# Two-layer graph network: neighbour-mean MLP, then segmented attention over edges

A Trainium2 kernel in raw Bass, and a series of changes to it. Each change is traced through the code, then its result is given.

The kernel runs 98 groups of 512 nodes and 49 groups of 512 edges through loops over four slots, with separate instruction streams for SP, Pool, Act, DVE and PE. First `table_d` is zero-filled by Act, edge attributes are summed per destination by a DVE scan, and Pool scatters the means into `table_d`. The node loop loads `x` and the aggregated rows, runs an MLP with layer norms, and stores `x1` back to `table_d` and a default result to `out`. The edge stage gathers source and destination rows, computes attention with a running maximum and scans, and scatters normalised rows into `out`. Ordering between the streams comes from semaphores: one count per stage, per-slot DMA counts that grow with each slot use, and loaded tables such as `need_zeroed` and `need_scattered` that tell how many earlier groups a step depends on.

## The inputs

The reference program's inputs, by name, type and shape:

~~~text
x: float32 [50000, 128]
src: int32 [25000]
dst: int32 [25000]
edge_attr_128: float32 [25000, 128]
L0_gnn_W1: float32 [256, 256]
L0_gnn_b1: float32 [256]
L0_gnn_W2: float32 [256, 128]
L0_gnn_b2: float32 [128]
L1_gnn_qkv_w: float32 [384, 128]
L1_gnn_qkv_b: float32 [384]
L1_gnn_out_w: float32 [128, 128]
L1_gnn_out_b: float32 [128]
~~~

## The kernel

This version passes the check below. Parts that the changes do not touch are left out, as marked.

~~~python
from contextlib import ExitStack
import concourse.bass as bass
from concourse import mybir
F32 = mybir.dt.float32
BF16 = mybir.dt.bfloat16
I32 = mybir.dt.int32
ALU = mybir.AluOpType
ACT = mybir.ActivationFunctionType
P = 128
NODES = 50000
EDGES = 25000
TILES = 4
GROUP = TILES * P
NG = -(-NODES // GROUP)
EG = -(-EDGES // GROUP)
EPAD = EG * GROUP
ET = EPAD // P
EROW = EPAD // P
HID = 256
HEADS = 8
HD = P // HEADS
EPS = 1e-5
FAR = 1.0e30
PAD_NODE = NODES
SKIP = 65536.0
ZROWS = -(-NODES // (EG * P))
ZSTEP = P * ZROWS
def build(nc, x, attr, dst_tile, next_tile, src_tile, dst_row, prev_row, first_dst, last_dst, w1, b1, w2, b2, qkv_wT, qkv_b, out_wT,
          out_b, ident_c, head_sum_c, head_pick_c, out):
    table_d = nc.dram_tensor("table_scratch", (NODES, P), F32).ap()
    same_d = nc.dram_tensor("same_scratch", (EPAD,), BF16).ap()
    reset_d = nc.dram_tensor("reset_scratch", (EPAD,), BF16).ap()
    rcount_d = nc.dram_tensor("rcount_scratch", (EPAD,), F32).ap()
    bias_d = nc.dram_tensor("bias_scratch", (6, P), BF16).ap()
    ctx = ExitStack()
    with ctx:
        def sb(name, shape, dt=F32):
            return ctx.enter_context(nc.sbuf_tensor(name, shape, dt))
        def sem(name):
            return ctx.enter_context(nc.semaphore(name))
        ident = sb("ident", [P, P])
        head_sum = sb("head_sum", [P, P])
        head_pick = sb("head_pick", [P, HEADS])
        w1_sb = sb("w1_sb", [P, 2, HID])
        w2_sb = sb("w2_sb", [P, 2, P])
        qkvw_sb = sb("qkvw_sb", [P, 3 * P])
        outw_sb = sb("outw_sb", [P, P])
        b1_sb = sb("b1_sb", [P, 2])
# ... lines 49 to 90 left out
        def lend(tensor, n, cols, dt=F32, parts=P):
            flat = tensor[:, :, :, :].rearrange("p a b c -> p (a b c)")[0:parts, n * EROW:n * EROW + cols]
            return flat if dt == F32 else flat.bitcast(dt)
        cur_r, prev_r = lend(hT, 0, EROW, I32), lend(hT, 1, EROW, I32)
        cur_rf, prev_rf, same_r = (lend(hT, n, EROW) for n in (2, 3, 4))
        edge_no_i = lend(hT, 5, EROW, I32)
        edge_no, first_r, start_r, count_r = (lend(hT, n, EROW) for n in (6, 7, 8, 9))
        rcount_r = lend(x1, 0, EROW)
        dst_i, next_i = lend(x1, 1, EROW, I32), lend(x1, 2, EROW, I32)
        dst_f, next_f, inner_f, scatter_f = (lend(x1, n, EROW) for n in (3, 4, 5, 6))
        first_i, first_f, first_c = lend(x1, 7, EG, I32, NG), lend(x1, 8, EG, parts=NG), lend(x1, 9, EG, parts=NG)
        edge_end_i, edge_end = lend(o2, 0, 1, I32), lend(o2, 1, 1)
        last_i, last_f = lend(o2, 2, 1, I32, EG), lend(o2, 3, 1, parts=EG)
        base_i, base_f, base_c = lend(o2, 4, NG, I32, EG), lend(o2, 5, NG, parts=EG), lend(o2, 6, NG, parts=EG)
        zbase_i, zbase_f, zbase_c = lend(o2, 7, EG, I32, EG), lend(o2, 8, EG, parts=EG), lend(o2, 9, EG, parts=EG)
        same_bf = sb("same_bf", [P, EROW], BF16)
        reset_bf = sb("reset_bf", [P, EROW], BF16)
        rcount_l = xn[0:ET // 2, 0, 0:2, :]
        src_idx = sb("src_idx", [P, 4, TILES], I32)
        out_idx = sb("out_idx", [P, 4, TILES], I32)
        xs = attr_sb
        reset_sb = same_sb
        xsT, xdT = xT, aT
        qT, qk, keep, drop = hT[:, 0, 0, :], hT[:, 0, 1, :], hT[:, 1, 0, :], hT[:, 1, 1, :]
        den, acc = sumT[:, 0:2, :], sumT[:, 2:4, :]
        attn, attnT = x1[:, 0, :, :], x1[:, 1, :, :].rearrange("p j f -> p (j f)")
        rise, decay = (x1[:, n, :, :].rearrange("p j f -> p (j f)") for n in (2, 3))
        prob, pv = sb("prob", [P, GROUP]), sb("pv", [P, GROUP])
        mx = sb("mx", [P, 4, GROUP + 1])
        rden = sb("rden", [P, TILES, HEADS])
        z3, o3 = xn, an
        xd = sb("xd", [P, 2, GROUP])
        st3 = sb("st3", [P, TILES, 6])
        mv3 = sb("mv3", [P, 4, TILES, 2])
        sd3 = sb("sd3", [P, 4, TILES])
        rs3 = sb("rs3", [P, 4, TILES])
        nb3 = sb("nb3", [P, 4, TILES])
        banks = [ctx.enter_context(nc.psum_tensor(f"bank{i}", [P, GROUP], F32)) for i in range(8)]
        names = """weights_in rows_in tiles_in attr_tail_in zeroed gate_act bias_out bias_in masks_out rcount_out rcount_in
            consts_set zeros_set iota_done gate_sp gate_dve setup_v setup_t setup_c gate
            a_T a_scan a_back a_mean
            n_T n_evac n_h n_relu n_y n_z n_stats n_aggr n_sd n_rs n_x1 n_z2 n_stats2 n_aggr2 n_sd2 n_rs2 n_nb2 n_out needs_made
            e_idx e_idx2 e_xd e_T e_evac e_q e_k e_v e_qT e_qk e_s e_mx e_keep e_drop e_rise e_decay e_prob e_pv e_den e_acc
            e_back e_rden e_attn e_attnT e_attnTs e_o e_z e_stats e_aggr e_sd e_rs e_nb e_out e_carry scattered stored needs_in""".split()
        s = {n: sem(n) for n in names}
        attr_in = [sem(f"attr_in{k}") for k in range(4)]
        zero_out = [sem(f"zero_out{k}") for k in range(4)]
        dst_in = [sem(f"dst_in{k}") for k in range(4)]
        same_in = [sem(f"same_in{k}") for k in range(4)]
        mean_out = [sem(f"mean_out{k}") for k in range(4)]
        node_in = [sem(f"node_in{k}") for k in range(4)]
        x1_out = [sem(f"x1_out{k}") for k in range(4)]
        o2_out = [sem(f"o2_out{k}") for k in range(4)]
        reset_in = [sem(f"reset_in{k}") for k in range(4)]
        gathered = [sem(f"gathered{k}") for k in range(4)]
        o3_out = [sem(f"o3_out{k}") for k in range(4)]
        def steps(eng, total, lag, body, begin=0):
            first = -(-(4 + lag) // 4) * 4
            last = (total - 1) // 4 * 4
            for g in range(begin, first):
                body(g, g % 4, g // 4)
            with eng.Fori(first // 4, last // 4) as i:
                for k in range(4):
                    body(i * 4 + k, k, i)
            for g in range(last, total + lag):
                body(g, g % 4, g // 4)
        def inside(g, total):
            return not isinstance(g, int) or 0 <= g < total
        def wait(eng, semaphore, value):
            if not isinstance(value, int) or value > 0:
                eng.wait_ge(semaphore, value)
        def slot_count(g, k, per, back=0):
            if isinstance(g, int):
                return ((g - k) // 4 + 1 - back) * per
            return (g - k) * (per // 4) + (1 - back) * per
        def node_base(g):
            return min(g * GROUP, NODES - GROUP) if isinstance(g, int) else g * GROUP
        def node_rows(t, g):
            return t[bass.ds(node_base(g), GROUP), :].rearrange("(p j) f -> p j f", j=TILES)
        def stand(eng, gate):
            eng.sem_inc(s[gate], 1)
        def all_uses(semaphores, total, per):
            return [(semaphores[k], slot_count((total - 1 - k) // 4 * 4 + k, k, per)) for k in range(4)]
        block = ctx.enter_context(nc.Block())
        @block.sync
        def _(sp):
            for t, src in ((cur_r, dst_row), (prev_r, prev_row)):
                sp.dma_start(t, src).then_inc(s["rows_in"], 16)
            for t, src in ((dst_i, dst_tile), (next_i, next_tile), (src_i[:, :], src_tile)):
                sp.dma_start(t, src).then_inc(s["tiles_in"], 16)
            sp.dma_start(first_i, first_dst.to_broadcast((NG, EG))).then_inc(s["needs_in"], 16)
            sp.dma_start(last_i, last_dst).then_inc(s["needs_in"], 16)
            for t, src in (
# ... lines 184 to 213 left out
            def edge_load(g, k, _=None):
                if not isinstance(g, int) or g < EG - 1:
                    wait(sp, s["a_T"], g - 3)
                    stand(sp, "gate_sp")
                    sp.dma_start(attr_sb[:, k, :, :],
                                 attr[bass.ds(g * GROUP, GROUP), :].rearrange("(j p) f -> p j f", p=P))\
                        .then_inc(attr_in[k], 16)
                if inside(g, EG):
                    wait(sp, s["a_scan"], g - 3)
                    stand(sp, "gate_sp")
                    sp.dma_start(same_sb[:, k, :],
                                 same_d[bass.ds(g * GROUP, GROUP)].unsqueeze(0).to_broadcast((P, GROUP)))\
                        .then_inc(same_in[k], 16)
            steps(sp, EG, 0, edge_load)
            sp.wait_ge(s["a_scan"], EG)
            def reset_load(g, k, _=None):
                if inside(g, EG):
                    wait(sp, s["e_keep"], g - 3)
                    stand(sp, "gate_sp")
                    sp.dma_start(reset_sb[:, k, :],
                                 reset_d[bass.ds(g * GROUP, GROUP)].unsqueeze(0).to_broadcast((P, GROUP)))\
                        .then_inc(reset_in[k], 16)
            for g in range(4):
                reset_load(g, g)
            sp.wait_ge(s["needs_made"], 1)
            def node_io(g, k, _=None):
                if inside(g, NG):
                    need = sp.value_load(need_scattered[:, bass.ds(g, 1)], min_val=1, max_val=EG)
                    wait(sp, s["n_T"], g - 3)
                    wait(sp, s["n_z"], g - 3)
                    stand(sp, "gate_sp")
                    sp.dma_start(xn[:, k, :, :], node_rows(x, g)).then_inc(node_in[k], 16)
                    sp.wait_ge(s["scattered"], need)
                    stand(sp, "gate_sp")
                    sp.dma_start(an[:, k, :, :], node_rows(table_d, g)).then_inc(node_in[k], 16)
                h, m = g - 5, (k - 5) % 4
                if inside(h, NG):
                    sp.wait_ge(s["n_x1"], h + 1)
                    if isinstance(h, int) and h == NG - 2:
                        sp.wait_ge(s["n_T"], NG)
                    if isinstance(h, int) and h == NG - 1:
                        sp.wait_ge(x1_out[(m - 1) % 4], slot_count(h - 1, (m - 1) % 4, 16))
                    stand(sp, "gate_sp")
                    sp.dma_start(node_rows(table_d, h), x1[:, m, :, :]).then_inc(x1_out[m], 16)
                h, m = g - 7, (k - 7) % 4
                if inside(h, NG):
                    sp.wait_ge(x1_out[m], slot_count(h, m, 16))
                    sp.sem_inc(s["stored"], 1)
                h, m = g - 8, k
                if inside(h, NG):
                    sp.wait_ge(s["n_out"], h + 1)
                    if isinstance(h, int) and h == NG - 1:
                        sp.wait_ge(o2_out[(m - 1) % 4], slot_count(h - 1, (m - 1) % 4, 16))
                    stand(sp, "gate_sp")
                    sp.dma_start(node_rows(out, h), o2[:, m, :, :]).then_inc(o2_out[m], 16)
            steps(sp, NG, 8, node_io)
            steps(sp, EG, 0, reset_load, begin=4)
        @block.gpsimd
        def _(pool):
            nc.gpsimd.iota(edge_no_i, pattern=[[1, EROW]], base=0, channel_multiplier=EROW)\
                .then_inc(s["iota_done"], 1)
            nc.gpsimd.iota(edge_end_i, pattern=[[0, 1]], base=GROUP, channel_multiplier=GROUP)\
                .then_inc(s["iota_done"], 1)
            nc.gpsimd.iota(base_i, pattern=[[GROUP, NG]], base=0, channel_multiplier=0).then_inc(s["iota_done"], 1)
            nc.gpsimd.iota(zbase_i, pattern=[[ZSTEP, EG]], base=0, channel_multiplier=0).then_inc(s["iota_done"], 1)
            def scatter(target, index, source, done):
                for j in range(TILES):
                    pool.indirect_dma_start(
                        out=target, out_offset=bass.IndirectOffsetOnAxis(ap=index[:, j:j + 1], axis=0),
                        in_=source(j), in_offset=None, bounds_check=NODES - 1, oob_is_err=False,
                    ).then_inc(done, 16)
            def gather(source, index, target, done):
                for j in range(TILES):
                    pool.indirect_dma_start(
                        out=target(j), out_offset=None, in_=source,
                        in_offset=bass.IndirectOffsetOnAxis(ap=index[:, j:j + 1], axis=0),
                        bounds_check=NODES - 1, oob_is_err=False,
                    ).then_inc(done, 16)
            pool.wait_ge(s["setup_v"], 20)
            pool.wait_ge(s["needs_made"], 1)
            for g in range(EG + 2):
                k, m = g % 4, (g - 2) % 4
                if g < EG:
                    pool.wait_ge(s["a_mean"], g + 1)
                    pool.wait_ge(s["zeroed"], pool.value_load(need_zeroed[:, g:g + 1], min_val=1, max_val=EG))
                    stand(pool, "gate")
                    scatter(table_d, scatter_i[:, g * TILES:(g + 1) * TILES], lambda j: rows[:, g, j, :], mean_out[k])
                if g >= 2:
                    pool.wait_ge(mean_out[m], slot_count(g - 2, m, 64))
                    pool.sem_inc(s["scattered"], 1)
            for g in range(EG):
                pool.wait_ge(s["stored"], pool.value_load(need_stored[:, g:g + 1], min_val=1, max_val=NG))
                wait(pool, dst_in[g % 4], slot_count(g, g % 4, 64, 1))
                stand(pool, "gate")
                gather(table_d, gather_i[:, g * TILES:(g + 1) * TILES], lambda j: rows[:, g, j, :], dst_in[g % 4])
            for semaphore, count in all_uses(x1_out, NG, 16):
                pool.wait_ge(semaphore, count)
            stand(pool, "gate")
            def layer1_rows(g, k, _=None):
                if inside(g, EG):
                    wait(pool, s["e_T"], g - 3)
                    wait(pool, gathered[k], slot_count(g, k, 64, 1))
                    stand(pool, "gate")
                    nc.gpsimd.tensor_copy(src_idx[:, k, :], src_i[:, bass.ds(g * TILES, TILES)])\
                        .then_inc(s["e_idx"], 1)
                    pool.wait_ge(s["e_idx"], g + 1)
                    stand(pool, "gate")
                    gather(table_d, src_idx[:, k, :], lambda j: xs[:, k, j, :], gathered[k])
                h = g - 8
                if inside(h, EG):
                    if isinstance(h, int) and h == 0:
                        for semaphore, count in all_uses(o2_out, NG, 16):
                            pool.wait_ge(semaphore, count)
                    wait(pool, o3_out[k], slot_count(h, k, 64, 1))
                    stand(pool, "gate")
                    nc.gpsimd.tensor_copy(out_idx[:, k, :], scatter_i[:, bass.ds(h * TILES, TILES)])\
                        .then_inc(s["e_idx2"], 1)
                    pool.wait_ge(s["e_idx2"], h + 1)
                    pool.wait_ge(s["e_out"], h + 1)
                    stand(pool, "gate")
                    scatter(out, out_idx[:, k, :], lambda j: o3[:, k, j, :], o3_out[k])
            steps(pool, EG, 8, layer1_rows)
            for semaphore, count in all_uses(o3_out, EG, 64):
                pool.wait_ge(semaphore, count)
        @block.scalar
        def _(act):
            act.wait_ge(s["zeros_set"], 1)
            def zero_fill(g, k, _=None):
                if inside(g, EG):
                    if isinstance(g, int) and g == EG - 1:
                        act.wait_ge(zero_out[(k - 1) % 4], slot_count(g - 1, (k - 1) % 4, 16))
                    base = min(g * ZSTEP, NODES - ZSTEP) if isinstance(g, int) else g * ZSTEP
                    act.dma_start(table_d[bass.ds(base, ZSTEP), :].rearrange("(p a b) f -> p a (b f)", p=P, b=4),
                                  zeros[:, :].unsqueeze(1).to_broadcast((P, ZROWS // 4, 4 * P)))\
                        .then_inc(zero_out[k], 16)
                h, m = g - 3, (k - 3) % 4
                if inside(h, EG):
                    act.wait_ge(zero_out[m], slot_count(h, m, 16))
                    act.sem_inc(s["zeroed"], 1)
            steps(act, EG, 3, zero_fill)
            def node_act(g, k, _=None):
                if inside(g, NG):
                    act.wait_ge(s["n_T"], g + 1)
                    wait(act, s["n_h"], g - 1)
                    nc.scalar.activation(xT[:, k % 2, :], banks[0][:, :], ACT.Copy)
                    nc.scalar.activation(aT[:, k % 2, :], banks[1][:, :], ACT.Copy).then_inc(s["n_evac"], 1)
                h, m = g - 1, (k - 1) % 4
                if inside(h, NG):
                    act.wait_ge(s["n_h"], h + 1)
                    wait(act, s["n_y"], h - 1)
                    for c in range(2):
                        i = nc.scalar.activation(hT[:, m % 2, c, :], banks[2 + 2 * (m % 2) + c][:, :], ACT.Relu,
                                                 bias=b1_sb[:, c:c + 1])
                    i.then_inc(s["n_relu"], 1)
                h, m = g - 3, (k - 3) % 4
                if inside(h, NG):
                    act.wait_ge(s["n_aggr"], h + 1)
                    nc.scalar.activation(sd1[:, m, :], mv1[:, m, :, 1], ACT.Sqrt, bias=eps[:, :])\
                        .then_inc(s["n_sd"], 1)
                h, m = g - 5, (k - 5) % 4
                if inside(h, NG):
                    act.wait_ge(s["n_aggr2"], h + 1)
                    nc.scalar.activation(sd2[:, m, :], mv2[:, m, :, 1], ACT.Sqrt, bias=eps[:, :])\
                        .then_inc(s["n_sd2"], 1)
                h, m = g - 6, (k - 6) % 4
                if inside(h, NG):
                    act.wait_ge(s["n_nb2"], h + 1)
                    for j in range(TILES):
                        i = nc.scalar.activation(o2[:, m, j, :], o2[:, m, j, :], ACT.Identity,
                                                 bias=nb2[:, m, j:j + 1], scale=rs2[:, m, j:j + 1])
                    i.then_inc(s["n_out"], 1)
# ... lines 385 to 388 left out
            def row_copy(h, m):
                if inside(h, EG):
                    act.wait_ge(dst_in[m], slot_count(h, m, 64))
                    wait(act, s["e_T"], h - 1)
                    nc.scalar.activation(xd[:, m % 2, :],
                                         rows[:, bass.ds(h, 1), :, :].rearrange("p g j f -> p (g j f)"), ACT.Copy)\
                        .then_inc(s["e_xd"], 1)
            row_copy(0, 0)
            def edge_act(g, k, q):
# ... lines 398 to 401 left out
                    act.activation(sd3[:, 0:len(four), :], mv3[:, 0:len(four), :, 1], ACT.Sqrt, bias=eps[:, :])\
                        .then_inc(s["e_sd"], 1)
                if inside(g, EG):
                    act.wait_ge(s["e_T"], g + 1)
                    wait(act, s["e_v"], g - 1)
                    nc.scalar.activation(xsT[:, k % 2, :], banks[0][:, :], ACT.Copy)
                    nc.scalar.activation(xdT[:, k % 2, :], banks[1][:, :], ACT.Copy).then_inc(s["e_evac"], 1)
                h = g - 2
                if inside(h, EG):
                    act.wait_ge(s["e_attnT"], h + 1)
                    wait(act, s["e_o"], h)
                    nc.scalar.activation(attnT, banks[6][:, :], ACT.Copy).then_inc(s["e_attnTs"], 1)
                h = g - 1
                if inside(h, EG):
                    act.wait_ge(s["e_q"], h + 1)
                    wait(act, s["e_qk"], h)
                    nc.scalar.activation(qT, banks[2][:, :], ACT.Identity, bias=qkvb_sb[:, 0:1])\
                        .then_inc(s["e_qT"], 1)
                h, m = g - 6, (k - 6) % 4
                if inside(h, EG):
                    act.wait_ge(s["e_nb"], q if k >= 2 else q - 1)
                    wait(act, o3_out[m], slot_count(h, m, 64, 1))
                    for j in range(TILES):
                        i = nc.scalar.activation(o3[:, m, j, :], z3[:, m, j, :], ACT.Identity,
                                                 bias=nb3[:, m, j:j + 1], scale=rs3[:, m, j:j + 1])
                    i.then_inc(s["e_out"], 1)
                h = g - 1
                if inside(h, EG):
                    act.wait_ge(s["e_drop"], h + 1)
                    wait(act, s["e_acc"], h)
                    nc.scalar.activation(decay, drop, ACT.Exp).then_inc(s["e_decay"], 1)
                    act.wait_ge(s["e_rise"], h + 1)
                    nc.scalar.activation(prob[:, :], rise, ACT.Exp).then_inc(s["e_prob"], 1)
                row_copy(g + 1, (k + 1) % 4)
            steps(act, EG, 6, edge_act)
        @block.vector
        def _(dve):
            V = nc.vector
            done = [0, 0]
            def then(ins):
                done[0] += 1
                ins.then_inc(s["setup_v"], 1)
                dve.wait_ge(s["setup_v"], done[0])
            def thenc(ins):
                done[1] += 1
                ins.then_inc(s["setup_c"], 1)
                dve.wait_ge(s["setup_c"], done[1])
            V.memset(zeros[:, :], 0.0).then_inc(s["zeros_set"], 1)
            V.memset(attr_tail[:, :, :], 0.0).then_inc(s["zeros_set"], 1)
            V.memset(ones3[:, :], 1.0)
# ... lines 452 to 505 left out
            def sums(g, k, _=None):
                if inside(g, EG):
                    dve.wait_ge(s["a_T"], g + 1)
                    dve.wait_ge(same_in[k], slot_count(g, k, 16))
                    wait(dve, s["a_back"], g - 3)
                    wait(dve, s["a_scan"], g)
                    start = 0.0 if isinstance(g, int) and g == 0 else sumT[:, (k - 1) % 4, GROUP - 1:GROUP]
                    V.tensor_tensor_scan(sumT[:, k, :], same_sb[:, k, :], banks[k % 2][:, :], start,
                                         ALU.mult, ALU.add).then_inc(s["a_scan"], 1)
                h, m = g - 1, (k - 1) % 4
                if inside(h, EG):
                    dve.wait_ge(s["a_back"], h + 1)
                    for j in range(TILES):
                        i = V.tensor_scalar(rows[:, bass.ds(h, 1), j, :].rearrange("p g f -> p (g f)"),
                                            banks[2 + m % 2][:, j * P:(j + 1) * P],
                                            rcount_t[:, bass.ds(h * TILES + j, 1)], None, ALU.mult)
                    i.then_inc(s["a_mean"], 1)
            steps(dve, EG, 1, sums)
            def norm_stats(z, stats, mv, stats_done, mv_done, h):
                for j in range(TILES):
                    i = V.bn_stats(stats[:, j, :], z[:, j, :])
                i.then_inc(stats_done, 1)
                dve.wait_ge(stats_done, h + 1)
                stand(dve, "gate_dve")
                for j in range(TILES):
                    i = V.bn_aggr(mv[:, j, :], stats[:, j, :])
                i.then_inc(mv_done, 1)
            def node_dve(g, k, _=None):
                h, m = g - 2, (k - 2) % 4
                if inside(h, NG):
                    dve.wait_ge(s["n_y"], h + 1)
                    wait(dve, x1_out[m], slot_count(h, m, 16, 1))
                    V.tensor_tensor(x1[:, m, :, :].rearrange("p j f -> p (j f)"), banks[6 + m % 2][:, :],
                                    xn[:, m, :, :].rearrange("p j f -> p (j f)"), ALU.add).then_inc(s["n_z"], 1)
# ... lines 540 to 551 left out
                if inside(h, NG):
                    dve.wait_ge(s["n_x1"], h + 1)
                    wait(dve, o2_out[m], slot_count(h, m, 16, 1))
                    V.tensor_tensor(o2[:, m, :, :], x1[:, m, :, :],
                                    outb_bc[:, :].unsqueeze(1).to_broadcast((P, TILES, P)), ALU.add)\
# ... lines 557 to 567 left out
            def edge_dve(g, k, q):
# ... lines 569 to 578 left out
                if inside(h, EG):
# ... lines 580 to 584 left out
                    V.tensor_tensor(attn[:, :, :].rearrange("p j (h d) -> p (j h) d", d=HD),
                                    banks[6][:, :].rearrange("p (a d) -> p a d", d=HD),
                                    rden[:, :, :].rearrange("p j h -> p (j h)").unsqueeze(2)
                                    .to_broadcast((P, TILES * HEADS, HD)), ALU.mult).then_inc(s["e_attn"], 1)
                h, m = g - 1, (k - 1) % 4
                if inside(h, EG):
                    dve.wait_ge(s["e_qT"], h + 1)
                    dve.wait_ge(s["e_k"], h + 1)
                    wait(dve, s["e_s"], h)
                    V.scalar_tensor_tensor(qk, banks[3][:, :], qkvb_sb[:, 1:2], qT, ALU.add, ALU.mult)\
                        .then_inc(s["e_qk"], 1)
                h, m = g - 2, (k - 2) % 4
                if inside(h, EG):
# ... lines 598 to 605 left out
                if inside(h, EG):
                    dve.wait_ge(s["e_s"], h + 1)
                    dve.wait_ge(reset_in[m], slot_count(h, m, 16))
                    wait(dve, s["e_carry"], h)
                    V.tensor_tensor_scan(mx[:, m, 1:GROUP + 1], reset_sb[:, m, :], banks[5][:, :],
                                         mx[:, m, 0:1], ALU.min, ALU.max).then_inc(s["e_mx"], 1)
                    dve.wait_ge(s["e_mx"], h + 1)
                    V.tensor_copy(mx[:, (m + 1) % 4, 0:1], mx[:, m, GROUP:GROUP + 1]).then_inc(s["e_carry"], 1)
                    V.tensor_tensor(keep, mx[:, m, 0:GROUP], reset_sb[:, m, :], ALU.min)\
                        .then_inc(s["e_keep"], 1)
                    dve.wait_ge(s["e_keep"], h + 1)
                    wait(dve, s["e_decay"], h)
                    V.tensor_tensor(drop, keep, mx[:, m, 1:GROUP + 1], ALU.subtract)\
                        .then_inc(s["e_drop"], 1)
                    wait(dve, s["e_prob"], h)
                    V.tensor_tensor(rise, banks[5][:, :], mx[:, m, 1:GROUP + 1], ALU.subtract)\
                        .then_inc(s["e_rise"], 1)
                h, m = g - 1, (k - 1) % 4
                if inside(h, EG):
                    first = isinstance(h, int) and h == 0
                    dve.wait_ge(s["e_prob"], h + 1)
                    dve.wait_ge(s["e_v"], h + 1)
                    V.scalar_tensor_tensor(pv[:, :], banks[4][:, :], qkvb_sb[:, 2:3], prob[:, :], ALU.add, ALU.mult)\
                        .then_inc(s["e_pv"], 1)
                    dve.wait_ge(s["e_decay"], h + 1)
                    wait(dve, s["e_den"], h)
                    wait(dve, s["e_back"], h - 1)
                    V.tensor_tensor_scan(den[:, m % 2, :], decay, prob[:, :],
                                         0.0 if first else den[:, (m + 1) % 2, GROUP - 1:GROUP],
                                         ALU.mult, ALU.add).then_inc(s["e_den"], 1)
                    dve.wait_ge(s["e_pv"], h + 1)
                    wait(dve, s["e_acc"], h)
                    V.tensor_tensor_scan(acc[:, m % 2, :], decay, pv[:, :],
                                         0.0 if first else acc[:, (m + 1) % 2, GROUP - 1:GROUP],
                                         ALU.mult, ALU.add).then_inc(s["e_acc"], 1)
            steps(dve, EG, 6, edge_dve)
        @block.tensor
        def _(pe):
            T = nc.tensor
# ... lines 645 to 661 left out
            def edge_sums(g, k, _=None):
                if inside(g, EG):
                    last = isinstance(g, int) and g == EG - 1
                    if not last:
                        pe.wait_ge(attr_in[k], slot_count(g, k, 16))
                    wait(pe, s["a_scan"], g - 1)
                    for j in range(TILES):
                        src = attr_tail[:, j, :] if last else attr_sb[:, k, j, :]
                        i = T.transpose(banks[k % 2][:, j * P:(j + 1) * P], src, ident[:, :])
                    i.then_inc(s["a_T"], 1)
                h, m = g - 1, (k - 1) % 4
                if inside(h, EG):
                    pe.wait_ge(s["a_scan"], h + 1)
                    wait(pe, s["a_mean"], h - 1)
                    for j in range(TILES):
                        i = T.transpose(banks[2 + m % 2][:, j * P:(j + 1) * P], sumT[:, m, j * P:(j + 1) * P],
                                        ident[:, :])
                    i.then_inc(s["a_back"], 1)
            steps(pe, EG, 1, edge_sums)
            pe.wait_ge(s["a_mean"], EG)
            pe.wait_ge(s["setup_c"], 7)
            pe.wait_ge(s["bias_in"], 16)
            def node_pe(g, k, _=None):
                if inside(g, NG):
                    pe.wait_ge(node_in[k], slot_count(g, k, 32))
                    wait(pe, s["n_evac"], g)
                    for src, bank in ((xn, 0), (an, 1)):
                        for j in range(TILES):
                            i = T.transpose(banks[bank][:, j * P:(j + 1) * P], src[:, k, j, :], ident[:, :])
                    i.then_inc(s["n_T"], 1)
                h, m = g - 1, (k - 1) % 4
                if inside(h, NG):
# ... lines 694 to 716 left out
            def edge_pe(g, k, _=None):
                h, m = g - 2, (k - 2) % 4
                if inside(h, EG):
                    pe.wait_ge(s["e_acc"], h + 1)
                    wait(pe, s["e_attnTs"], h)
                    wait(pe, s["e_z"], h)
# ... lines 723 to 728 left out
                if inside(g, EG):
                    pe.wait_ge(gathered[k], slot_count(g, k, 64))
                    pe.wait_ge(s["e_xd"], g + 1)
                    wait(pe, s["e_evac"], g)
                    for j in range(TILES):
                        T.transpose(banks[0][:, j * P:(j + 1) * P], xs[:, k, j, :], ident[:, :])
                    for j in range(TILES):
                        i = T.transpose(banks[1][:, j * P:(j + 1) * P], xd[:, k % 2, j * P:(j + 1) * P], ident[:, :])
                    i.then_inc(s["e_T"], 1)
                if inside(h, EG):
                    pe.wait_ge(s["e_attn"], h + 1)
# ... lines 740 to 743 left out
                if inside(h, EG):
                    pe.wait_ge(s["e_evac"], h + 1)
                    wait(pe, s["e_qT"], h)
                    T.matmul(banks[2][:, :], qkvw_sb[:, 0:P], xdT[:, m % 2, :], start=True, stop=True)\
                        .then_inc(s["e_q"], 1)
                    wait(pe, s["e_qk"], h)
                    T.matmul(banks[3][:, :], qkvw_sb[:, P:2 * P], xsT[:, m % 2, :], start=True, stop=True)\
                        .then_inc(s["e_k"], 1)
                    wait(pe, s["e_pv"], h)
                    T.matmul(banks[4][:, :], qkvw_sb[:, 2 * P:3 * P], xsT[:, m % 2, :], start=True, stop=True)\
                        .then_inc(s["e_v"], 1)
                h, m = g - 2, (k - 2) % 4
                if inside(h, EG):
# ... lines 757 to 764 left out
                if inside(h, EG):
                    pe.wait_ge(s["e_qk"], h + 1)
                    wait(pe, s["e_rise"], h)
                    T.matmul(banks[5][:, :], head_sum[:, :], qk, start=True, stop=True).then_inc(s["e_s"], 1)
            steps(pe, EG, 2, edge_pe)
def kernel(x, src, dst, edge_attr_128, L0_gnn_W1, L0_gnn_b1, L0_gnn_W2, L0_gnn_b2, L1_gnn_qkv_w, L1_gnn_qkv_b,
# ... lines 771 to 796 left out
    args = {k: nc.dram_tensor(k, v.shape, mybir.dt.from_np(v.dtype), kind="ExternalInput").ap()
            for k, v in ins.items()}
    out = nc.dram_tensor("out", (NODES, P), F32, kind="ExternalOutput").ap()
# ... lines 800 to 803 left out
~~~

## The check

Each version is built for the chip and then run in the instruction-level simulator with its race detector on. The run must end, and the outputs must be finite and agree with the reference within bounds. A version can fail by a data race (a PSUM bank conflict among them), a semaphore race, a deadlock, NaN or inf, wrong values, a read of memory that it has not written, or a refusal by the build. The simulator fills memory that was never written with NaN and refuses most reads of bytes that still belong to an earlier tile.

## Change 1, to the kernel above

~~~diff
--- before.py
+++ after.py
@@ -27,7 +27,8 @@
 ZSTEP = P * ZROWS
 def build(nc, x, attr, dst_tile, next_tile, src_tile, dst_row, prev_row, first_dst, last_dst, w1, b1, w2, b2, qkv_wT, qkv_b, out_wT,
           out_b, ident_c, head_sum_c, head_pick_c, out):
-    table_d = nc.dram_tensor("table_scratch", (NODES, P), F32).ap()
+    agg_d = nc.dram_tensor("agg_scratch", (NODES, P), F32).ap()
+    x1_d = nc.dram_tensor("x1_scratch", (NODES, P), F32).ap()
     same_d = nc.dram_tensor("same_scratch", (EPAD,), BF16).ap()
     reset_d = nc.dram_tensor("reset_scratch", (EPAD,), BF16).ap()
     rcount_d = nc.dram_tensor("rcount_scratch", (EPAD,), F32).ap()
@@ -245,16 +246,14 @@
                     sp.dma_start(xn[:, k, :, :], node_rows(x, g)).then_inc(node_in[k], 16)
                     sp.wait_ge(s["scattered"], need)
                     stand(sp, "gate_sp")
-                    sp.dma_start(an[:, k, :, :], node_rows(table_d, g)).then_inc(node_in[k], 16)
+                    sp.dma_start(an[:, k, :, :], node_rows(agg_d, g)).then_inc(node_in[k], 16)
                 h, m = g - 5, (k - 5) % 4
                 if inside(h, NG):
                     sp.wait_ge(s["n_x1"], h + 1)
-                    if isinstance(h, int) and h == NG - 2:
-                        sp.wait_ge(s["n_T"], NG)
                     if isinstance(h, int) and h == NG - 1:
                         sp.wait_ge(x1_out[(m - 1) % 4], slot_count(h - 1, (m - 1) % 4, 16))
                     stand(sp, "gate_sp")
-                    sp.dma_start(node_rows(table_d, h), x1[:, m, :, :]).then_inc(x1_out[m], 16)
+                    sp.dma_start(node_rows(x1_d, h), x1[:, m, :, :]).then_inc(x1_out[m], 16)
                 h, m = g - 7, (k - 7) % 4
                 if inside(h, NG):
                     sp.wait_ge(x1_out[m], slot_count(h, m, 16))
@@ -297,15 +296,14 @@
                     pool.wait_ge(s["a_mean"], g + 1)
                     pool.wait_ge(s["zeroed"], pool.value_load(need_zeroed[:, g:g + 1], min_val=1, max_val=EG))
                     stand(pool, "gate")
-                    scatter(table_d, scatter_i[:, g * TILES:(g + 1) * TILES], lambda j: rows[:, g, j, :], mean_out[k])
+                    scatter(agg_d, scatter_i[:, g * TILES:(g + 1) * TILES], lambda j: rows[:, g, j, :], mean_out[k])
                 if g >= 2:
                     pool.wait_ge(mean_out[m], slot_count(g - 2, m, 64))
                     pool.sem_inc(s["scattered"], 1)
             for g in range(EG):
                 pool.wait_ge(s["stored"], pool.value_load(need_stored[:, g:g + 1], min_val=1, max_val=NG))
-                wait(pool, dst_in[g % 4], slot_count(g, g % 4, 64, 1))
                 stand(pool, "gate")
-                gather(table_d, gather_i[:, g * TILES:(g + 1) * TILES], lambda j: rows[:, g, j, :], dst_in[g % 4])
+                gather(x1_d, gather_i[:, g * TILES:(g + 1) * TILES], lambda j: rows[:, g, j, :], dst_in[g % 4])
             for semaphore, count in all_uses(x1_out, NG, 16):
                 pool.wait_ge(semaphore, count)
             stand(pool, "gate")
@@ -318,7 +316,7 @@
                         .then_inc(s["e_idx"], 1)
                     pool.wait_ge(s["e_idx"], g + 1)
                     stand(pool, "gate")
-                    gather(table_d, src_idx[:, k, :], lambda j: xs[:, k, j, :], gathered[k])
+                    gather(x1_d, src_idx[:, k, :], lambda j: xs[:, k, j, :], gathered[k])
                 h = g - 8
                 if inside(h, EG):
                     if isinstance(h, int) and h == 0:
@@ -343,7 +341,7 @@
                     if isinstance(g, int) and g == EG - 1:
                         act.wait_ge(zero_out[(k - 1) % 4], slot_count(g - 1, (k - 1) % 4, 16))
                     base = min(g * ZSTEP, NODES - ZSTEP) if isinstance(g, int) else g * ZSTEP
-                    act.dma_start(table_d[bass.ds(base, ZSTEP), :].rearrange("(p a b) f -> p a (b f)", p=P, b=4),
+                    act.dma_start(agg_d[bass.ds(base, ZSTEP), :].rearrange("(p a b) f -> p a (b f)", p=P, b=4),
                                   zeros[:, :].unsqueeze(1).to_broadcast((P, ZROWS // 4, 4 * P)))\
                         .then_inc(zero_out[k], 16)
                 h, m = g - 3, (k - 3) % 4
@@ -417,6 +415,11 @@
                     wait(act, s["e_qk"], h)
                     nc.scalar.activation(qT, banks[2][:, :], ACT.Identity, bias=qkvb_sb[:, 0:1])\
                         .then_inc(s["e_qT"], 1)
+                    act.wait_ge(s["e_drop"], h + 1)
+                    wait(act, s["e_acc"], h)
+                    nc.scalar.activation(decay, drop, ACT.Exp).then_inc(s["e_decay"], 1)
+                    act.wait_ge(s["e_rise"], h + 1)
+                    nc.scalar.activation(prob[:, :], rise, ACT.Exp).then_inc(s["e_prob"], 1)
                 h, m = g - 6, (k - 6) % 4
                 if inside(h, EG):
                     act.wait_ge(s["e_nb"], q if k >= 2 else q - 1)
~~~

The change splits table_d into agg_d and x1_d, removes the n_T wait in node_io and the dst_in wait before the gathers, and adds the decay and prob Exp lines after qT. Two things are to be checked: whether row_copy's dst_in[m] count can be met only by its own group's gather, and whether the e_decay and e_prob counts match the groups that edge_dve waits for.

`gather` issues four indirect DMAs of 16, so one group adds 64 to `dst_in[g % 4]`, and groups 0, 4, ..., 48 share `dst_in[0]`. `row_copy(0, 0)` waits for `slot_count(0, 0, 64)` = 64. With the deleted line gone, the Pool loop waits only on `stored`, which counts `x1` stores and not gathers, so group 4's DMAs can be in flight beside group 0's. The Trainium skill's DMA page says each of 16 engines posts its own +1, and that DMAs in flight on one semaphore can fill a count early. The 64 can then contain group 4's increments while `rows[:, 0, j, :]` is partly unwritten. This is a semaphore race, and a chip could read stale rows.

`edge_act` now holds the `decay` and `prob` pair twice for `h = g - 1`, so both counts rise by two per group. After group 0, `e_decay` is 2 and already satisfies DVE's wait for group 1. That second fault is met later, because `row_copy(0, 0)` precedes `edge_act` on Act.

Verdict: it fails with a semaphore race.

Result: the version failed with a semaphore race.

~~~text
SemaphoreRace: Activation (I-4323) waits for semaphore $188 dst_in0 >= 64, which can be met by Pool (I-2086) (incremented it to 16), Pool (I-2089) (incremented it to 32), Pool (I-2092) (incremented it to 48), Pool (I-2095) (incremented it to 64) and also by Pool (I-2086) (incremented it to 16), Pool (I-2089) (incremented it to 32), Pool (I-2092) (incremented it to 48), Pool (I-2095) (incremented it to 64), Pool (I-2178) (incremented it to 80), Pool (I-2181) (incremented it to 96), Pool (I-2184) (incremented it to 112), Pool (I-2187) (incremented it to 128), Pool (I-2270) (incremented it to 144), Pool (I-2273) (incremented it to 160), Pool (I-2276) (incremented it to 176), Pool (I-2279) (incremented it to 192), Pool (I-2362) (incremented it to 208), Pool (I-2365) (incremented it to 224), Pool (I-2368) (incremented it to 240), Pool (I-2371) (incremented it to 256), Pool (I-2454) (incremented it to 272), Pool (I-2457) (incremented it to 288), Pool (I-2460) (incremented it to 304), Pool (I-2463) (incremented it to 320), Pool (I-2546) (incremented it to 336), Pool (I-2549) (incremented it to 352), Pool (I-2552) (incremented it to 368), Pool (I-2555) (incremented it to 384), Pool (I-2638) (incremented it to 400), Pool (I-2641) (incremented it to 416), Pool (I-2644) (incremented it to 4 [cut]
~~~

## Change 2, to the kernel above

~~~diff
--- before.py
+++ after.py
@@ -27,7 +27,8 @@
 ZSTEP = P * ZROWS
 def build(nc, x, attr, dst_tile, next_tile, src_tile, dst_row, prev_row, first_dst, last_dst, w1, b1, w2, b2, qkv_wT, qkv_b, out_wT,
           out_b, ident_c, head_sum_c, head_pick_c, out):
-    table_d = nc.dram_tensor("table_scratch", (NODES, P), F32).ap()
+    agg_d = nc.dram_tensor("agg_scratch", (NODES, P), F32).ap()
+    x1_d = nc.dram_tensor("x1_scratch", (NODES, P), F32).ap()
     same_d = nc.dram_tensor("same_scratch", (EPAD,), BF16).ap()
     reset_d = nc.dram_tensor("reset_scratch", (EPAD,), BF16).ap()
     rcount_d = nc.dram_tensor("rcount_scratch", (EPAD,), F32).ap()
@@ -245,16 +246,14 @@
                     sp.dma_start(xn[:, k, :, :], node_rows(x, g)).then_inc(node_in[k], 16)
                     sp.wait_ge(s["scattered"], need)
                     stand(sp, "gate_sp")
-                    sp.dma_start(an[:, k, :, :], node_rows(table_d, g)).then_inc(node_in[k], 16)
+                    sp.dma_start(an[:, k, :, :], node_rows(agg_d, g)).then_inc(node_in[k], 16)
                 h, m = g - 5, (k - 5) % 4
                 if inside(h, NG):
                     sp.wait_ge(s["n_x1"], h + 1)
-                    if isinstance(h, int) and h == NG - 2:
-                        sp.wait_ge(s["n_T"], NG)
                     if isinstance(h, int) and h == NG - 1:
                         sp.wait_ge(x1_out[(m - 1) % 4], slot_count(h - 1, (m - 1) % 4, 16))
                     stand(sp, "gate_sp")
-                    sp.dma_start(node_rows(table_d, h), x1[:, m, :, :]).then_inc(x1_out[m], 16)
+                    sp.dma_start(node_rows(x1_d, h), x1[:, m, :, :]).then_inc(x1_out[m], 16)
                 h, m = g - 7, (k - 7) % 4
                 if inside(h, NG):
                     sp.wait_ge(x1_out[m], slot_count(h, m, 16))
@@ -297,7 +296,7 @@
                     pool.wait_ge(s["a_mean"], g + 1)
                     pool.wait_ge(s["zeroed"], pool.value_load(need_zeroed[:, g:g + 1], min_val=1, max_val=EG))
                     stand(pool, "gate")
-                    scatter(table_d, scatter_i[:, g * TILES:(g + 1) * TILES], lambda j: rows[:, g, j, :], mean_out[k])
+                    scatter(agg_d, scatter_i[:, g * TILES:(g + 1) * TILES], lambda j: rows[:, g, j, :], mean_out[k])
                 if g >= 2:
                     pool.wait_ge(mean_out[m], slot_count(g - 2, m, 64))
                     pool.sem_inc(s["scattered"], 1)
@@ -305,7 +304,7 @@
                 pool.wait_ge(s["stored"], pool.value_load(need_stored[:, g:g + 1], min_val=1, max_val=NG))
                 wait(pool, dst_in[g % 4], slot_count(g, g % 4, 64, 1))
                 stand(pool, "gate")
-                gather(table_d, gather_i[:, g * TILES:(g + 1) * TILES], lambda j: rows[:, g, j, :], dst_in[g % 4])
+                gather(x1_d, gather_i[:, g * TILES:(g + 1) * TILES], lambda j: rows[:, g, j, :], dst_in[g % 4])
             for semaphore, count in all_uses(x1_out, NG, 16):
                 pool.wait_ge(semaphore, count)
             stand(pool, "gate")
@@ -318,7 +317,7 @@
                         .then_inc(s["e_idx"], 1)
                     pool.wait_ge(s["e_idx"], g + 1)
                     stand(pool, "gate")
-                    gather(table_d, src_idx[:, k, :], lambda j: xs[:, k, j, :], gathered[k])
+                    gather(x1_d, src_idx[:, k, :], lambda j: xs[:, k, j, :], gathered[k])
                 h = g - 8
                 if inside(h, EG):
                     if isinstance(h, int) and h == 0:
@@ -341,9 +340,12 @@
             def zero_fill(g, k, _=None):
                 if inside(g, EG):
                     if isinstance(g, int) and g == EG - 1:
-                        act.wait_ge(zero_out[(k - 1) % 4], slot_count(g - 1, (k - 1) % 4, 16))
+                        act.wait_ge(zero_out[(k - 1) % 4], slot_count(g - 1, (k - 1) % 4, 32))
                     base = min(g * ZSTEP, NODES - ZSTEP) if isinstance(g, int) else g * ZSTEP
-                    act.dma_start(table_d[bass.ds(base, ZSTEP), :].rearrange("(p a b) f -> p a (b f)", p=P, b=4),
+                    act.dma_start(agg_d[bass.ds(base, ZSTEP), :].rearrange("(p a b) f -> p a (b f)", p=P, b=4),
+                                  zeros[:, :].unsqueeze(1).to_broadcast((P, ZROWS // 4, 4 * P)))\
+                        .then_inc(zero_out[k], 16)
+                    act.dma_start(x1_d[bass.ds(base, ZSTEP), :].rearrange("(p a b) f -> p a (b f)", p=P, b=4),
                                   zeros[:, :].unsqueeze(1).to_broadcast((P, ZROWS // 4, 4 * P)))\
                         .then_inc(zero_out[k], 16)
                 h, m = g - 3, (k - 3) % 4
~~~

The change splits table_d into agg_d and x1_d, drops one n_T wait, and has zero_fill clear both tables with two DMAs on zero_out[k]. Two things are to be checked: whether the zero_out[m] wait ahead of zeroed is met only after group h's fills have landed, and whether node_io's x1_d stores come after the zeros for the same rows.

`zero_fill` now issues two DMAs per group, to `agg_d` and to `x1_d`, each adding 16 to `zero_out[k]`, so one use is worth 32. The wait in front of `act.sem_inc(s["zeroed"], 1)` still asks for `slot_count(h, m, 16)`. At `g` = 3 and `h` = 0 it wants 16 on `zero_out[0]`, with both fills of group 0 issued and nothing between them. The Trainium skill's DMA page gives no completion order between two such DMAs and says their increments mix. The 16 may come from either fill or from parts of both, which is a semaphore race at this wait. At `h` = 4 the wait is 32, which group 0's fills alone supply, so `zeroed` can run ahead of uncleared rows on a chip too.

`node_io` stores group 0 at `g` = 5, after `n_T` reaches 2. PE's group 1 follows `n_evac` 1, which Act issues behind its `zero_out` waits. The last of these asks for 13 × 16 = 208 on `zero_out[0]`, where 416 are posted. The order of the stores after the zeros therefore rests on the same short count.

Verdict: it fails with a semaphore race.

Result: the version failed with a semaphore race.

~~~text
SemaphoreRace: Activation (I-3955) waits for semaphore $184 zero_out0 >= 16, which can be met by Activation (I-3946) (incremented it to 16) and also by Activation (I-3947) (incremented it to 32): on hardware the wait may pass after either.
~~~

## Change 3, to the kernel above

~~~diff
--- before.py
+++ after.py
@@ -27,7 +27,8 @@
 ZSTEP = P * ZROWS
 def build(nc, x, attr, dst_tile, next_tile, src_tile, dst_row, prev_row, first_dst, last_dst, w1, b1, w2, b2, qkv_wT, qkv_b, out_wT,
           out_b, ident_c, head_sum_c, head_pick_c, out):
-    table_d = nc.dram_tensor("table_scratch", (NODES, P), F32).ap()
+    agg_d = nc.dram_tensor("agg_scratch", (NODES, P), F32).ap()
+    x1_d = nc.dram_tensor("x1_scratch", (NODES, P), F32).ap()
     same_d = nc.dram_tensor("same_scratch", (EPAD,), BF16).ap()
     reset_d = nc.dram_tensor("reset_scratch", (EPAD,), BF16).ap()
     rcount_d = nc.dram_tensor("rcount_scratch", (EPAD,), F32).ap()
@@ -245,16 +246,14 @@
                     sp.dma_start(xn[:, k, :, :], node_rows(x, g)).then_inc(node_in[k], 16)
                     sp.wait_ge(s["scattered"], need)
                     stand(sp, "gate_sp")
-                    sp.dma_start(an[:, k, :, :], node_rows(table_d, g)).then_inc(node_in[k], 16)
+                    sp.dma_start(an[:, k, :, :], node_rows(agg_d, g)).then_inc(node_in[k], 16)
                 h, m = g - 5, (k - 5) % 4
                 if inside(h, NG):
                     sp.wait_ge(s["n_x1"], h + 1)
-                    if isinstance(h, int) and h == NG - 2:
-                        sp.wait_ge(s["n_T"], NG)
                     if isinstance(h, int) and h == NG - 1:
                         sp.wait_ge(x1_out[(m - 1) % 4], slot_count(h - 1, (m - 1) % 4, 16))
                     stand(sp, "gate_sp")
-                    sp.dma_start(node_rows(table_d, h), x1[:, m, :, :]).then_inc(x1_out[m], 16)
+                    sp.dma_start(node_rows(x1_d, h), x1[:, m, :, :]).then_inc(x1_out[m], 16)
                 h, m = g - 7, (k - 7) % 4
                 if inside(h, NG):
                     sp.wait_ge(x1_out[m], slot_count(h, m, 16))
@@ -297,15 +296,14 @@
                     pool.wait_ge(s["a_mean"], g + 1)
                     pool.wait_ge(s["zeroed"], pool.value_load(need_zeroed[:, g:g + 1], min_val=1, max_val=EG))
                     stand(pool, "gate")
-                    scatter(table_d, scatter_i[:, g * TILES:(g + 1) * TILES], lambda j: rows[:, g, j, :], mean_out[k])
+                    scatter(agg_d, scatter_i[:, g * TILES:(g + 1) * TILES], lambda j: rows[:, g, j, :], mean_out[k])
                 if g >= 2:
                     pool.wait_ge(mean_out[m], slot_count(g - 2, m, 64))
                     pool.sem_inc(s["scattered"], 1)
             for g in range(EG):
                 pool.wait_ge(s["stored"], pool.value_load(need_stored[:, g:g + 1], min_val=1, max_val=NG))
-                wait(pool, dst_in[g % 4], slot_count(g, g % 4, 64, 1))
                 stand(pool, "gate")
-                gather(table_d, gather_i[:, g * TILES:(g + 1) * TILES], lambda j: rows[:, g, j, :], dst_in[g % 4])
+                gather(x1_d, gather_i[:, g * TILES:(g + 1) * TILES], lambda j: rows[:, g, j, :], dst_in[g % 4])
             for semaphore, count in all_uses(x1_out, NG, 16):
                 pool.wait_ge(semaphore, count)
             stand(pool, "gate")
@@ -318,7 +316,7 @@
                         .then_inc(s["e_idx"], 1)
                     pool.wait_ge(s["e_idx"], g + 1)
                     stand(pool, "gate")
-                    gather(table_d, src_idx[:, k, :], lambda j: xs[:, k, j, :], gathered[k])
+                    gather(x1_d, src_idx[:, k, :], lambda j: xs[:, k, j, :], gathered[k])
                 h = g - 8
                 if inside(h, EG):
                     if isinstance(h, int) and h == 0:
@@ -341,14 +339,17 @@
             def zero_fill(g, k, _=None):
                 if inside(g, EG):
                     if isinstance(g, int) and g == EG - 1:
-                        act.wait_ge(zero_out[(k - 1) % 4], slot_count(g - 1, (k - 1) % 4, 16))
+                        act.wait_ge(zero_out[(k - 1) % 4], slot_count(g - 1, (k - 1) % 4, 32))
                     base = min(g * ZSTEP, NODES - ZSTEP) if isinstance(g, int) else g * ZSTEP
-                    act.dma_start(table_d[bass.ds(base, ZSTEP), :].rearrange("(p a b) f -> p a (b f)", p=P, b=4),
+                    act.dma_start(agg_d[bass.ds(base, ZSTEP), :].rearrange("(p a b) f -> p a (b f)", p=P, b=4),
+                                  zeros[:, :].unsqueeze(1).to_broadcast((P, ZROWS // 4, 4 * P)))\
+                        .then_inc(zero_out[k], 16)
+                    act.dma_start(x1_d[bass.ds(base, ZSTEP), :].rearrange("(p a b) f -> p a (b f)", p=P, b=4),
                                   zeros[:, :].unsqueeze(1).to_broadcast((P, ZROWS // 4, 4 * P)))\
                         .then_inc(zero_out[k], 16)
                 h, m = g - 3, (k - 3) % 4
                 if inside(h, EG):
-                    act.wait_ge(zero_out[m], slot_count(h, m, 16))
+                    act.wait_ge(zero_out[m], slot_count(h, m, 32))
                     act.sem_inc(s["zeroed"], 1)
             steps(act, EG, 3, zero_fill)
             def node_act(g, k, _=None):
~~~

The change splits table_d into agg_d and x1_d, zero-fills both with zero_out waits of 32 per use, and removes one n_T wait and the dst_in wait before the gathers. Two things are to be checked: whether each zero_out wait covers both fills of its group, and whether the dst_in[m] count in row_copy can come only from gathers up to that group.

Each `zero_fill` use issues two DMAs of 16 on `zero_out[k]`, and both waits now count 32 per use. Group 4's fills on slot 0 are issued only after `h` = 0 was awaited at `g` = 3, so the count at each wait holds nothing from a later use. At `g` = 48 the clamped base is 48976, which overlaps group 47's rows 48128 to 49151. The wait on `zero_out[3]` for 12 × 32 = 384 covers both of group 47's fills. This place holds.

`row_copy(h, m)` waits for `slot_count(h, m, 64)` on `dst_in[m]`, which is 64 for group 0. A gather adds 4 × 16 = 64, and groups 0, 4, ..., 48 all add to `dst_in[0]`. Pool now issues group after group behind `stored` alone, a count of `x1` stores, so nothing holds group 4 until group 0 has landed. The Trainium skill's DMA page states that engines finish independently and that a later DMA's early increments can fill an earlier DMA's count. The wait for 64 can pass with part of group 0's `rows` still old: a semaphore race, harmful on a chip as well.

Verdict: it fails with a semaphore race.

Result: the version failed with a semaphore race.

~~~text
SemaphoreRace: Activation (I-4336) waits for semaphore $188 dst_in0 >= 64, which can be met by Pool (I-2086) (incremented it to 16), Pool (I-2089) (incremented it to 32), Pool (I-2092) (incremented it to 48), Pool (I-2095) (incremented it to 64) and also by Pool (I-2086) (incremented it to 16), Pool (I-2089) (incremented it to 32), Pool (I-2092) (incremented it to 48), Pool (I-2095) (incremented it to 64), Pool (I-2178) (incremented it to 80), Pool (I-2181) (incremented it to 96), Pool (I-2184) (incremented it to 112), Pool (I-2187) (incremented it to 128), Pool (I-2270) (incremented it to 144), Pool (I-2273) (incremented it to 160), Pool (I-2276) (incremented it to 176), Pool (I-2279) (incremented it to 192), Pool (I-2362) (incremented it to 208), Pool (I-2365) (incremented it to 224), Pool (I-2368) (incremented it to 240), Pool (I-2371) (incremented it to 256), Pool (I-2454) (incremented it to 272), Pool (I-2457) (incremented it to 288), Pool (I-2460) (incremented it to 304), Pool (I-2463) (incremented it to 320), Pool (I-2546) (incremented it to 336), Pool (I-2549) (incremented it to 352), Pool (I-2552) (incremented it to 368), Pool (I-2555) (incremented it to 384), Pool (I-2638) (incremented it to 400), Pool (I-2641) (incremented it to 416), Pool (I-2644) (incremented it to 4 [cut]
~~~

## Change 4, to the kernel above

~~~diff
--- before.py
+++ after.py
@@ -27,7 +27,8 @@
 ZSTEP = P * ZROWS
 def build(nc, x, attr, dst_tile, next_tile, src_tile, dst_row, prev_row, first_dst, last_dst, w1, b1, w2, b2, qkv_wT, qkv_b, out_wT,
           out_b, ident_c, head_sum_c, head_pick_c, out):
-    table_d = nc.dram_tensor("table_scratch", (NODES, P), F32).ap()
+    agg_d = nc.dram_tensor("agg_scratch", (NODES, P), F32).ap()
+    x1_d = nc.dram_tensor("x1_scratch", (NODES, P), F32).ap()
     same_d = nc.dram_tensor("same_scratch", (EPAD,), BF16).ap()
     reset_d = nc.dram_tensor("reset_scratch", (EPAD,), BF16).ap()
     rcount_d = nc.dram_tensor("rcount_scratch", (EPAD,), F32).ap()
@@ -245,16 +246,14 @@
                     sp.dma_start(xn[:, k, :, :], node_rows(x, g)).then_inc(node_in[k], 16)
                     sp.wait_ge(s["scattered"], need)
                     stand(sp, "gate_sp")
-                    sp.dma_start(an[:, k, :, :], node_rows(table_d, g)).then_inc(node_in[k], 16)
+                    sp.dma_start(an[:, k, :, :], node_rows(agg_d, g)).then_inc(node_in[k], 16)
                 h, m = g - 5, (k - 5) % 4
                 if inside(h, NG):
                     sp.wait_ge(s["n_x1"], h + 1)
-                    if isinstance(h, int) and h == NG - 2:
-                        sp.wait_ge(s["n_T"], NG)
                     if isinstance(h, int) and h == NG - 1:
                         sp.wait_ge(x1_out[(m - 1) % 4], slot_count(h - 1, (m - 1) % 4, 16))
                     stand(sp, "gate_sp")
-                    sp.dma_start(node_rows(table_d, h), x1[:, m, :, :]).then_inc(x1_out[m], 16)
+                    sp.dma_start(node_rows(x1_d, h), x1[:, m, :, :]).then_inc(x1_out[m], 16)
                 h, m = g - 7, (k - 7) % 4
                 if inside(h, NG):
                     sp.wait_ge(x1_out[m], slot_count(h, m, 16))
@@ -297,7 +296,7 @@
                     pool.wait_ge(s["a_mean"], g + 1)
                     pool.wait_ge(s["zeroed"], pool.value_load(need_zeroed[:, g:g + 1], min_val=1, max_val=EG))
                     stand(pool, "gate")
-                    scatter(table_d, scatter_i[:, g * TILES:(g + 1) * TILES], lambda j: rows[:, g, j, :], mean_out[k])
+                    scatter(agg_d, scatter_i[:, g * TILES:(g + 1) * TILES], lambda j: rows[:, g, j, :], mean_out[k])
                 if g >= 2:
                     pool.wait_ge(mean_out[m], slot_count(g - 2, m, 64))
                     pool.sem_inc(s["scattered"], 1)
@@ -305,7 +304,7 @@
                 pool.wait_ge(s["stored"], pool.value_load(need_stored[:, g:g + 1], min_val=1, max_val=NG))
                 wait(pool, dst_in[g % 4], slot_count(g, g % 4, 64, 1))
                 stand(pool, "gate")
-                gather(table_d, gather_i[:, g * TILES:(g + 1) * TILES], lambda j: rows[:, g, j, :], dst_in[g % 4])
+                gather(x1_d, gather_i[:, g * TILES:(g + 1) * TILES], lambda j: rows[:, g, j, :], dst_in[g % 4])
             for semaphore, count in all_uses(x1_out, NG, 16):
                 pool.wait_ge(semaphore, count)
             stand(pool, "gate")
@@ -318,7 +317,7 @@
                         .then_inc(s["e_idx"], 1)
                     pool.wait_ge(s["e_idx"], g + 1)
                     stand(pool, "gate")
-                    gather(table_d, src_idx[:, k, :], lambda j: xs[:, k, j, :], gathered[k])
+                    gather(x1_d, src_idx[:, k, :], lambda j: xs[:, k, j, :], gathered[k])
                 h = g - 8
                 if inside(h, EG):
                     if isinstance(h, int) and h == 0:
@@ -341,14 +340,17 @@
             def zero_fill(g, k, _=None):
                 if inside(g, EG):
                     if isinstance(g, int) and g == EG - 1:
-                        act.wait_ge(zero_out[(k - 1) % 4], slot_count(g - 1, (k - 1) % 4, 16))
+                        act.wait_ge(zero_out[(k - 1) % 4], slot_count(g - 1, (k - 1) % 4, 32))
                     base = min(g * ZSTEP, NODES - ZSTEP) if isinstance(g, int) else g * ZSTEP
-                    act.dma_start(table_d[bass.ds(base, ZSTEP), :].rearrange("(p a b) f -> p a (b f)", p=P, b=4),
+                    act.dma_start(agg_d[bass.ds(base, ZSTEP), :].rearrange("(p a b) f -> p a (b f)", p=P, b=4),
+                                  zeros[:, :].unsqueeze(1).to_broadcast((P, ZROWS // 4, 4 * P)))\
+                        .then_inc(zero_out[k], 16)
+                    act.dma_start(x1_d[bass.ds(base, ZSTEP), :].rearrange("(p a b) f -> p a (b f)", p=P, b=4),
                                   zeros[:, :].unsqueeze(1).to_broadcast((P, ZROWS // 4, 4 * P)))\
                         .then_inc(zero_out[k], 16)
                 h, m = g - 3, (k - 3) % 4
                 if inside(h, EG):
-                    act.wait_ge(zero_out[m], slot_count(h, m, 16))
+                    act.wait_ge(zero_out[m], slot_count(h, m, 32))
                     act.sem_inc(s["zeroed"], 1)
             steps(act, EG, 3, zero_fill)
             def node_act(g, k, _=None):
~~~

The change splits table_d into agg_d and x1_d, zero-fills both with zero_out waits of 32 per use, and removes the n_T wait in node_io. Two things are to be checked: whether node_io's stores to x1_d are ordered after the zero fill of the same rows, and whether every an load from agg_d follows all scatters into its rows.

`zero_fill` posts 32 per use on `zero_out[k]` and waits for 32 per use of group `h = g - 3`. Group 4's fills on slot 0 follow the wait for group 0 at `g` = 3, so no count mixes two groups. The last waits, `h` = 45 to 48, end with 13 × 32 = 416 on `zero_out[0]`, and all precede `node_act` on Act. `node_io` stores group 0 at `g` = 5, after `wait(sp, s["n_T"], g - 3)` for 2. PE's group 1 follows `wait(pe, s["n_evac"], g)` for 1, which `node_act(0)` supplies. Every `x1_d` fill has landed before the first store.

`scattered` rises once per edge group, after `mean_out[m]` shows its four scatters, 64 per use. `sp.wait_ge(s["scattered"], need)` stands before the `an` load, and no need value or row index changes. The dropped `n_T` wait kept group 96's store, rows 49152 to 49663, behind group 97's load from row 49488. That store now writes `x1_d` while the load reads `agg_d`, so they share no bytes.

Verdict: it passes the check.

Result: the version passed the check.

## Change 5, to the kernel above

~~~diff
--- before.py
+++ after.py
@@ -249,8 +249,6 @@
                 h, m = g - 5, (k - 5) % 4
                 if inside(h, NG):
                     sp.wait_ge(s["n_x1"], h + 1)
-                    if isinstance(h, int) and h == NG - 2:
-                        sp.wait_ge(s["n_T"], NG)
                     if isinstance(h, int) and h == NG - 1:
                         sp.wait_ge(x1_out[(m - 1) % 4], slot_count(h - 1, (m - 1) % 4, 16))
                     stand(sp, "gate_sp")
~~~

The change removes the wait on n_T that node_io makes before it stores x1 group NG - 2 to table_d. Two things are to be checked: whether the n_x1 wait orders that store after the last an load, whose rows overlap it, and whether the stores of groups NG - 2 and NG - 1 reach their shared rows in order.

Group 96's store goes out at `g` = 101 and writes rows 49152 to 49663. The last `an` load, group 97, starts at `node_base` 49488, so 176 rows overlap. At `g` = 100 SP has already passed `sp.wait_ge(s["n_out"], h + 1)` with `h` = 92, which asks for 93. Act makes that increment in `node_act(98)`, behind the `act.wait_ge(s["n_T"], g + 1)` of `node_act(97)`, which asks for 98. `n_T` reaches 98 after PE's transposes of group 97, and these wait for `node_in[1]` at 25 × 32 = 800, which needs both loads of group 97. The load has landed before the store is issued, and the removed line asked for the same 98. `n_x1` is not needed for this order.

For `h` = 97 the wait on `x1_out[(m - 1) % 4]` stays. It asks for `slot_count(96, 0, 16)` = 25 × 16 = 400 on `x1_out[0]`, and groups 0, 4, ..., 96 post exactly 400. Group 97's store is therefore issued after group 96's has landed in the shared rows.

Verdict: it passes the check.

Result: the version passed the check.

## Change 6, to the kernel above

~~~diff
--- before.py
+++ after.py
@@ -348,7 +348,7 @@
                         .then_inc(zero_out[k], 16)
                 h, m = g - 3, (k - 3) % 4
                 if inside(h, EG):
-                    act.wait_ge(zero_out[m], slot_count(h, m, 16))
+                    act.wait_ge(zero_out[m], slot_count(h, m, 32))
                     act.sem_inc(s["zeroed"], 1)
             steps(act, EG, 3, zero_fill)
             def node_act(g, k, _=None):
~~~

The change raises the count per slot use that zero_fill waits for on zero_out[m] before it increments zeroed from 16 to 32. Two things are to be checked: whether the DMAs issued on the scalar queue before each such wait bring zero_out[m] to slot_count(h, m, 32), and whether zeroed reaches every count that the scatters take from need_zeroed.

`zero_fill(g)` issues one DMA per group, adding 16 to `zero_out[k]`. At `g` = 3, Act has issued the fills of groups 0 to 3, one per slot, and then waits for `h` = 0 with `slot_count(0, 0, 32)` = 32 on `zero_out[0]`. Only group 0 has used that slot, so the semaphore stops at 16. The next 16 would come from group 4's fill, which `zero_fill(4)` issues on the same Act stream behind this wait. Act waits for its own later instruction and never moves on.

`zeroed` is incremented only after that wait, so it stays at 0. Pool's first scatter waits for `zeroed` at a value loaded with `min_val=1`, so it is never issued and `scattered` stays 0. In `node_io(0)` SP waits for `scattered` at a value of at least 1 before the `an` load. `node_in[0]` therefore gets 16 from the `x` load, while PE waits for 32, and `n_T` never rises. With Act stopped inside `zero_fill`, no stream can supply the missing count, and the program deadlocks.

Verdict: it deadlocks.

Result: the version deadlocked.

~~~text
DeadlockException: Deadlock detected!
simulate(): machine quiescent with 26 timeline(s) still parked — deadlock:
  core 0 I-204: parked on SemWait { wait: SyncWait { sync_type: semaphore, id: 177, ant_name: Some("scattered"), wait_mode: sem_ge_reg, wait_value: None, wait_reg: Some("SP_tmp_load_needs_i_192") }, receive_overhead_ns: 0 }
  core 0 I-3952: parked on SemWait { wait: SyncWait { sync_type: semaphore, id: 184, ant_name: Some("zero_out0"), wait_mode: sem_ge_imm, wait_value: Some(32), wait_reg: None }, receive_overhead_ns: 4 }
  core 0 I-5271: parked on SemWait { wait: SyncWait { sync_type: semaphore, id: 128, ant_name: Some("n_y"), wait_mode: sem_ge_imm, wait_value: Some(1), wait_reg: None }, receive_overhead_ns: 7 }
[cut]
~~~
